# Finer PE waits and interleaved gate logits in the attention phase's tensor-engine rounds

A Trainium2 kernel in raw Bass, reviewed for correctness before it was run.

## The reference

~~~python
import numpy as np
import jax
import jax.numpy as jnp
def _softmax(x, axis=-1):
    return jax.nn.softmax(x, axis=axis)
def _gelu(x):
    return jax.nn.gelu(x, approximate=True)
def _silu(x):
    return jax.nn.silu(x)
def _sigmoid(x):
    return jax.nn.sigmoid(x)
def _layernorm(x, axis=-1, eps=1e-05):
    m = jnp.mean(x, axis=axis, keepdims=True)
    v = jnp.var(x, axis=axis, keepdims=True)
    return (x - m) / jnp.sqrt(v + eps)
def _scatter_add(tgt, idx, src, axis=0):
    return tgt.at[idx].add(src)
def _segment_sum(src, seg, n):
    return jax.ops.segment_sum(src, seg, n)
kernel_name = 'mk_sandwich_d1_jaxref_r4_12094c'
def setup_inputs(seed: int=0):
    np.random.seed(seed)
    _w = jnp.asarray
    def _L0_attn_setup():
        import jax, jax.numpy as jnp
        import numpy as np
        N_HEAD = 16
        HEAD_SIZE = 256
        EMBED = 256
        MULTI_HEAD_SIZE = HEAD_SIZE // N_HEAD
        B, S = (4, 512)
        key = jax.random.key(seed)
        k1, k2, k3, k4 = jax.random.split(key, 4)
        x = jax.random.normal(k1, (B, S, EMBED), dtype=jnp.float32)
        w_qkv = jax.random.normal(k2, (3 * HEAD_SIZE, EMBED), dtype=jnp.float32) * 0.02
        w_proj = jax.random.normal(k3, (EMBED, HEAD_SIZE), dtype=jnp.float32) * 0.02
        b_proj = jax.random.normal(k4, (EMBED,), dtype=jnp.float32) * 0.02
        return {'x': x, 'w_qkv': w_qkv, 'w_proj': w_proj, 'b_proj': b_proj}
    _L0_attn_in = _L0_attn_setup()
    def _L0_ffn_setup():
        import jax, jax.numpy as jnp
        import numpy as np
        E = 16
        F_C = 2.0
        D = 256
        I = 4 * D
        IS = 2 * D
        B, S = (4, 256)
        key = jax.random.key(seed)
        ks = jax.random.split(key, 8)
        w = 0.02
        return {'hidden_states': jax.random.normal(ks[0], (B, S, D), dtype=jnp.float32), 'gate_w': jax.random.normal(ks[1], (E, D), dtype=jnp.float32) * w, 'Wg': jax.random.normal(ks[2], (E, I, D), dtype=jnp.float32) * w, 'Wu': jax.random.normal(ks[3], (E, I, D), dtype=jnp.float32) * w, 'Wd': jax.random.normal(ks[4], (E, D, I), dtype=jnp.float32) * w, 'Sg': jax.random.normal(ks[5], (IS, D), dtype=jnp.float32) * w, 'Su': jax.random.normal(ks[6], (IS, D), dtype=jnp.float32) * w, 'Sd': jax.random.normal(ks[7], (D, IS), dtype=jnp.float32) * w}
    _L0_ffn_in = _L0_ffn_setup()
    _d = {'L0_attn_x': _L0_attn_in['x'], 'L0_attn_w_qkv': _L0_attn_in['w_qkv'], 'L0_attn_w_proj': _L0_attn_in['w_proj'], 'L0_attn_b_proj': _L0_attn_in['b_proj'], 'L0_ffn_gate_w': _L0_ffn_in['gate_w'], 'L0_ffn_Wg': _L0_ffn_in['Wg'], 'L0_ffn_Wu': _L0_ffn_in['Wu'], 'L0_ffn_Wd': _L0_ffn_in['Wd'], 'L0_ffn_Sg': _L0_ffn_in['Sg'], 'L0_ffn_Su': _L0_ffn_in['Su'], 'L0_ffn_Sd': _L0_ffn_in['Sd']}
    _x0 = _d['L0_attn_x']
    _d['L0_attn_x'] = jax.random.normal(jax.random.fold_in(jax.random.key(seed), 1), (8, 1024, 256), dtype=_x0.dtype)
    del _x0
    return _d
def reference(L0_attn_x, L0_attn_w_qkv, L0_attn_w_proj, L0_attn_b_proj, L0_ffn_gate_w, L0_ffn_Wg, L0_ffn_Wu, L0_ffn_Wd, L0_ffn_Sg, L0_ffn_Su, L0_ffn_Sd):
    def _L0_attn_ref(x, w_qkv, w_proj, b_proj):
        import jax, jax.numpy as jnp
        import numpy as np
        N_HEAD = 16
        HEAD_SIZE = 256
        EMBED = 256
        MULTI_HEAD_SIZE = HEAD_SIZE // N_HEAD
        B, S = (4, 512)
        qkv = jnp.einsum('bse,he->bsh', x, w_qkv)
        q, k, v = jnp.split(qkv, 3, axis=-1)
        scale = 1.0 / np.sqrt(MULTI_HEAD_SIZE).astype(np.float32)
        scores = jnp.einsum('bqh,bkh->bqk', q, k) * scale
        probs = jax.nn.softmax(scores, axis=-1)
        out = jnp.einsum('bqk,bkh->bqh', probs, v)
        Bn, Sn, H = out.shape
        out = jnp.swapaxes(out, 1, 2).reshape(Bn, Sn, H)
        out = jnp.einsum('bsh,eh->bse', out, w_proj) + b_proj
        return out
    def _L0_ffn_ref(hidden_states, gate_w, Wg, Wu, Wd, Sg, Su, Sd):
        import jax, jax.numpy as jnp
        import numpy as np
        E = 16
        F_C = 2.0
        D = 256
        I = 4 * D
        IS = 2 * D
        B, S = (4, 256)
        b, s, d = hidden_states.shape
        T = b * s
        C = int(T * F_C / E)
        flat_x = hidden_states.reshape(T, d)
        logits = flat_x @ gate_w.T
        scores = jax.nn.softmax(logits, axis=-1).T
        topk_weight, topk_idx = jax.lax.top_k(scores, C)
        xg = flat_x[topk_idx]
        g = jnp.einsum('ecd,eid->eci', xg, Wg)
        u = jnp.einsum('ecd,eid->eci', xg, Wu)
        h = jax.nn.gelu(g, approximate=False) * u
        eo = jnp.einsum('eci,edi->ecd', h, Wd)
        eo = eo * topk_weight[..., None]
        flat_out = jnp.zeros_like(flat_x).at[topk_idx.reshape(-1)].add(eo.reshape(-1, d))
        out = flat_out.reshape(b, s, d)
        sg = hidden_states @ Sg.T
        su = hidden_states @ Su.T
        shared = jax.nn.gelu(sg, approximate=False) * su @ Sd.T
        return out + shared
    x = L0_attn_x
    x = x + _layernorm(_L0_attn_ref(_layernorm(x, axis=-1), L0_attn_w_qkv, L0_attn_w_proj, L0_attn_b_proj), axis=-1)
    x = x + _layernorm(_L0_ffn_ref(_layernorm(x, axis=-1), L0_ffn_gate_w, L0_ffn_Wg, L0_ffn_Wu, L0_ffn_Wd, L0_ffn_Sg, L0_ffn_Su, L0_ffn_Sd), axis=-1)
    return x
_drawn_inputs = setup_inputs
def setup_inputs(seed=0):
    import zlib
    import numpy as np
    out = dict(_drawn_inputs(seed))
    spreads = {}
    factors = {}
    for name, (base, spread) in spreads.items():
        noise = np.random.default_rng([zlib.crc32(name.encode()), seed]).standard_normal(out[name].shape)
        drawn = base * np.exp(spread * noise) if base else spread * noise
        out[name] = jnp.asarray(drawn.astype(out[name].dtype))
    for name, factor in factors.items():
        out[name] = (out[name] * factor).astype(out[name].dtype)
    return out
~~~

## The kernel before

This version passed the check below.

Parts that the change does not touch are left out, as marked.

~~~python
import itertools
import numpy as np
from contextlib import ExitStack
import concourse.bass as bass
from concourse import mybir
F32 = mybir.dt.float32
F32R = mybir.dt.float32r
BF16 = mybir.dt.bfloat16
I32 = mybir.dt.int32
ALU = mybir.AluOpType
ACT = mybir.ActivationFunctionType
AX = mybir.AxisListType
NB, S, D = 8, 1024, 256
T = NB * S
P = 128
E = 16
CAP = 2 * T // E
I_EXP, I_SH = 4 * D, 2 * D
KD = D // P
NT = S // P
NU = T // 512
ROW = D + E
EPS = 1e-5
XS = 4
GROUPS, GE = 4, 4
NSB = 11
NSD = 2 * NB - NSB
# ... lines 28 to 47 left out
        v.drain()
    if part == 1:
        last = v.scalar_tensor_tensor(shift, mv[:, 0:n, 0], -1.0, y, ALU.mult, ALU.mult)
    return last
def rows_of(dram, b):
    return dram.rearrange("(b h p j) c -> b p h (j c)", b=NB, h=2, p=P)[b]
class Setup:
    def __init__(self, io, c, sem, Y, XNB, xn2T, ps):
        self.io, self.c, self.ps = io, c, ps
        part = lambda t, i: t.rearrange("p a b -> p (a b)")[:, i * KD * D:(i + 1) * KD * D].rearrange("p (k d) -> p k d", k=KD)
        self.raw = {n: part(Y[:, :, :], i) for i, n in enumerate(("wq", "wk", "wv", "wp"))}
        self.mf = part(xn2T[:, :, :], 2)
        n = KD * I_SH
        rows = XNB[:, :, :].rearrange("p a b -> p (a b)")
        self.raw_sh = {"g": rows[:, 0:n], "u": rows[:, n:2 * n], "d": xn2T[:, :, :].rearrange("p a b -> p (a b)")[:, 0:n]}
        self.s_ld = {n: sem("s_ld_" + n) for n in self.raw}
        self.s_sh = {n: sem("s_sh_" + n) for n in self.raw_sh}
        self.s_c, self.s_id = sem("s_c"), sem("s_id")
        self.s_m, self.s_mf = sem("s_m"), sem("s_mf")
        self.s_w, self.s_whi = sem("s_w"), sem("s_whi")
    def sync(self, sp):
        for n in self.raw:
            sp.dma_start(self.raw[n], self.io[n]).then_inc(self.s_ld[n], 16)
        sp.dma_start(self.c.gw[:, :, :], self.io["gate"]).then_inc(self.s_c, 16)
        sp.dma_start(self.c.bias[:, :], self.io["bias"].partition_broadcast(P)).then_inc(self.s_c, 16)
        for w in "gud":
            sp.dma_start(self.raw_sh[w], self.io["s" + w].rearrange("p a n -> p (a n)")).then_inc(self.s_sh[w], 16)
    def pool(self, g):
        ident = self.c.ident[:, :]
        g.memset(ident, 0.0)
        g.drain()
        g.affine_select(out=ident, in_=ident, compare_op=ALU.not_equal, fill=1.0, base=0, pattern=[[-1, P]],
                        channel_multiplier=1).then_inc(self.s_id, 1)
    def tensor(self, pe):
        pe.wait_ge(self.s_ld["wq"], 16)
        pe.wait_ge(self.s_ld["wk"], 16)
        for m in range(KD):
            for k in range(KD):
                i = pe.matmul(self.ps[:, m, 0:D], self.raw["wq"][:, k, m * P:(m + 1) * P], self.raw["wk"][:, k, :],
                              start=(k == 0), stop=(k == KD - 1))
        i.then_inc(self.s_m, 1)
        pe.wait_ge(self.s_id, 1)
        pe.wait_ge(self.s_mf, 1)
    def scalar(self, a):
        a.wait_ge(self.s_m, 1)
        a.activation(self.mf, self.ps[:, 0:KD, 0:D], ACT.Copy, scale=0.25).then_inc(self.s_mf, 1)
    def vector(self, v):
        for n, dst in (("m", self.c.m), ("wv", self.c.wv), ("wp", self.c.wp)):
            if n == "m":
                v.wait_ge(self.s_mf, 1)
                src = self.mf
            else:
                v.wait_ge(self.s_ld[n], 16)
                src = self.raw[n]
            v.tensor_copy(dst[0][:, :, :], src)
            v.drain()
            v.tensor_tensor(dst[1][:, :, :], src, dst[0][:, :, :].bitcast(F32), ALU.subtract).then_inc(self.s_w, 1)
    def shared_hi(self, a, i):
        w = "gud"[i]
        a.wait_ge(self.s_sh[w], 16)
        a.activation(self.c.sw[w][0].rearrange("p a n -> p (a n)"), self.raw_sh[w], ACT.Copy).then_inc(self.s_whi, 1)
    def shared_lo(self, v, i):
        hi, lo = (t.rearrange("p a n -> p (a n)") for t in self.c.sw["gud"[i]])
        v.wait_ge(self.s_whi, i + 1)
        v.tensor_tensor(lo, self.raw_sh["gud"[i]], hi.bitcast(F32), ALU.subtract)
def attention(nc, io, c):
    with ExitStack() as ctx:
        sb = lambda n, s, d=F32: ctx.enter_context(nc.sbuf_tensor(n, s, d))
        pair = lambda n, s: (sb(n + "_hi", s, F32R), sb(n + "_lo", s, F32R))
        X = sb("X", [P, XS, NT, D])
        xn, Y = (c.X1a[:, z, :].rearrange("p (t d) -> p t d", t=NT) for z in range(2))
        xnT = pair("xnT", [P, KD, S])
        tT = pair("tT", [P, KD, S])
        V = pair("V", [P, NT, D])
        Pr = sb("Pr", [P, 2, S])
        PT = pair("PT", [P, 2, NT, P])
        O = pair("O", [P, NT, D])
        XNB = sb("XNB", [P, NT, ROW])
        xn2T = sb("xn2T", [P, KD, S])
        negmax, rowsum, rinv = sb("negmax", [P, NT]), sb("rowsum", [P, NT]), sb("rinv", [P, NT])
        st = [sb(f"st{n}", [P, NT, 6]) for n in range(3)]
        mv = [sb(f"mv{n}", [P, NT, 2]) for n in range(3)]
        rs = [sb(f"rs{n}", [P, NT]) for n in range(3)]
        shift = [sb(f"shift{n}", [P, NT]) for n in range(3)]
        ve, tmp = sb("ve", [P, NT]), sb("tmp", [P, NT])
        gmax, gsum, SM = sb("gmax", [P, NT]), sb("gsum", [P, NT]), sb("SM", [P, NT, E])
        psS = ctx.enter_context(nc.psum_tensor("psS", [P, 4, 512], F32))
        psPT = ctx.enter_context(nc.psum_tensor("psPT", [P, S], F32))
        psO = ctx.enter_context(nc.psum_tensor("psO", [P, 512], F32))
        psL = ctx.enter_context(nc.psum_tensor("psL", [P, 512], F32))
        sem = lambda n: ctx.enter_context(nc.semaphore(n))
        s_x = sem("s_x")
        s_tr, s_xh, s_xl = sem("s_tr"), sem("s_xh"), sem("s_xl")
        s_tt, s_th, s_tl = sem("s_tt"), sem("s_th"), sem("s_tl")
        s_v, s_vh, s_vl = sem("s_v"), sem("s_vh"), sem("s_vl")
        s_y, s_yb = sem("s_y"), sem("s_yb")
        s_tr2, s_n2 = sem("s_tr2"), sem("s_n2")
        s_lg = sem("s_lg")
        s_s, s_max, s_exp, s_ri = sem("s_s"), sem("s_max"), sem("s_exp"), sem("s_ri")
        s_t, s_pth, s_ptl = sem("s_t"), sem("s_pth"), sem("s_ptl")
        s_pv, s_oh, s_ol = sem("s_pv"), sem("s_oh"), sem("s_ol")
        s_r1, s_xn, s_ry, s_yn, s_x1, s_r2, s_xn2 = (sem(n) for n in ("s_r1", "s_xn", "s_ry", "s_yn", "s_x1", "s_r2", "s_xn2"))
        s_sm, s_sme, s_sc = sem("s_sm"), sem("s_sme"), sem("s_sc")
        s_x1st, s_xnst, s_xtst = sem("s_x1st"), sem("s_xnst"), sem("s_xtst")
        setup = Setup(io, c, sem, Y, XNB, xn2T, psS)
        blk = ctx.enter_context(nc.Block())
        def output_bank(i):
            return (psO, psL)[i % 2][:, 0:D]
        class Round:
            def __init__(self, r, attn=True, post=True, gate=True, ln_next=True):
                self.r, self.attn, self.post, self.gate, self.ln_next = r, attn, post, gate, ln_next
        def rounds(eng, body):
            body(Round(0, post=False, gate=False))
            body(Round(1, gate=False))
            body(Round(2))
            with eng.Fori(3, NB - 1) as r:
                body(Round(r))
            body(Round(NB - 1, ln_next=False))
            body(Round(NB, attn=False, ln_next=False))
            body(Round(NB + 1, attn=False, post=False, ln_next=False))
        @blk.sync
        def _(sp):
            def slot(b):
                return X[:, b % XS, :, :].rearrange("p (h j) c -> p h (j c)", h=2)
            sp.dma_start(slot(0), rows_of(io["x"], 0)).then_inc(s_x, 16)
            setup.sync(sp)
            def body(R):
                r = R.r
                if R.ln_next:
                    wait(sp, s_x, 16 * (r + 1))
                    wait(sp, s_x1st, 16 * (r + 2 - XS))
                    sp.dma_start(slot(r + 1), rows_of(io["x"], r + 1)).then_inc(s_x, 16)
                if R.gate:
                    wait(sp, s_n2, 4 * (r - 1))
                    sp.dma_start(io["XN2T"][r - 2], xn2T[:, :, :]).then_inc(s_xtst, 16)
                    wait(sp, s_sc, r - 1)
                    sp.dma_start(rows_of(io["XN"], r - 2),
                                 XNB[:, :, :].rearrange("p (h j) c -> p h (j c)", h=2)).then_inc(s_xnst, 16)
                if R.post:
                    wait(sp, s_x1, 2 * r)
                    sp.dma_start(rows_of(io["out"], r - 1),
                                 slot(r - 1)).then_inc(s_x1st, 16)
            rounds(sp, body)
            sp.wait_ge(s_x1st, 16 * NB)
            sp.wait_ge(s_xtst, 16 * NB)
            sp.dma_start(c.XR0[:, :, :], io["XN2T"][0][:, :, 0:512]).then_inc(c.s_xr0, 16)
            sp.wait_ge(s_xnst, 16 * NB)
            sp.wait_ge(c.s_xr0, 16)
        @blk.tensor
        def _(pe):
            def turn_x(b, ks):
                for k in ks:
                    dk, ht = k % 2, k // 2
                    if dk == 0:
                        wait(pe, s_xn, 2 * b + ht + 1)
                    for j in range(4):
                        i = pe.transpose(psS[:, k, j * P:(j + 1) * P], xn[:, 4 * ht + j, dk * P:(dk + 1) * P], c.ident[:, :])
                    i.then_inc(s_tr, 1)
            setup.tensor(pe)
            turn_x(0, range(4))
            pe.wait_ge(setup.s_w, 3)
            pe.wait_ge(setup.s_c, 32)
            def body(R):
                r = R.r
                if R.gate:
                    wait(pe, s_xn2, 2 * (r - 1))
                    for k in range(4):
                        dk, ht = k % 2, k // 2
                        if R.attn:
                            wait(pe, s_xl, 4 * r + k + 1)
                        for j in range(4):
                            i = pe.transpose(psS[:, k, j * P:(j + 1) * P], XNB[:, 4 * ht + j, dk * P:(dk + 1) * P], c.ident[:, :])
                        i.then_inc(s_tr2, 1)
                if R.post:
                    wait(pe, s_ol, 8 * r)
                    for k in range(4):
                        hm, jp = k // 2, k % 2
                        if R.gate:
                            wait(pe, s_n2, 4 * (r - 2) + k + 1)
                        elif R.attn:
                            wait(pe, s_xl, 4 * r + k + 1)
                        for jj in range(2):
                            for q in range(2):
                                ot = 2 * (2 * jp + jj) + q
                                i = mm3(pe, psS[:, k, jj * D:(jj + 1) * D],
                                        O[0][:, ot, hm * P:(hm + 1) * P], O[1][:, ot, hm * P:(hm + 1) * P],
                                        c.wp[0][:, q, :], c.wp[1][:, q, :], q == 0, q == 1)
                        i.then_inc(s_y, 1)
                if R.gate:
                    wait(pe, s_n2, 4 * (r - 1))
                    wait(pe, s_sm, r - 2)
                    wait(pe, s_ol, 8 * r if R.attn else 8 * NB)
                    for t in range(NT):
                        for k in range(KD):
                            i = pe.matmul(psL[:, t * E:(t + 1) * E], xn2T[:, k, t * P:(t + 1) * P], c.gw[:, k, :],
                                          start=(k == 0), stop=(k == KD - 1))
                    i.then_inc(s_lg, 1)
                if R.attn:
                    wait(pe, s_xl, 4 * (r + 1))
                    if R.post:
                        wait(pe, s_yb, 4 * r)
                    for k in range(4):
                        m, h = k % 2, k // 2
                        for kk in range(KD):
                            w = [c.m[z][:, kk, m * P:(m + 1) * P] for z in (0, 1)]
                            x = [xnT[z][:, kk, h * 512:(h + 1) * 512] for z in (0, 1)]
                            i = mm3(pe, psS[:, k, :], w[0], w[1], x[0], x[1], kk == 0, kk == KD - 1)
                        i.then_inc(s_tt, 1)
                if R.attn:
                    for k in range(4):
                        wait(pe, s_tl, 4 * r + k + 1)
                        for t2 in range(2):
                            t = 2 * k + t2
                            for kk in range(KD):
                                w = [xnT[z][:, kk, t * P:(t + 1) * P] for z in (0, 1)]
                                i = mm3(pe, psS[:, k, t2 * D:(t2 + 1) * D], w[0], w[1],
                                        c.wv[0][:, kk, :], c.wv[1][:, kk, :], kk == 0, kk == KD - 1)
                        i.then_inc(s_v, 1)
                    for step in range(NT + 2):
                        i0, i1, i2 = step, step - 1, step - 2
                        if i0 < NT:
                            b = 2 * (i0 % 2)
                            if i0 < 2:
                                wait(pe, s_vl, 4 * r + 2 * i0 + 2)
                            else:
                                wait(pe, s_exp, 8 * r + i0 - 1)
                            for n in range(2):
                                for kk in range(KD):
                                    w = [tT[z][:, kk, i0 * P:(i0 + 1) * P] for z in (0, 1)]
                                    x = [xnT[z][:, kk, n * 512:(n + 1) * 512] for z in (0, 1)]
                                    i = mm3(pe, psS[:, b + n, :], w[0], w[1], x[0], x[1], kk == 0, kk == KD - 1)
                            i.then_inc(s_s, 1)
                        if R.ln_next and i0 >= NT:
                            if i0 == NT:
                                wait(pe, s_exp, 8 * r + 7)
                                turn_x(r + 1, (0, 1))
                            else:
                                wait(pe, s_exp, 8 * r + 8)
                                turn_x(r + 1, (2, 3))
                        def turn_p():
                            wait(pe, s_exp, 8 * r + i1 + 1)
                            wait(pe, s_ptl, 2 * (8 * r + i1))
                            for t in range(NT):
                                i = pe.transpose(psPT[:, t * P:(t + 1) * P], Pr[:, i1 % 2, t * P:(t + 1) * P], c.ident[:, :])
                                if t % 4 == 3:
                                    i.then_inc(s_t, 1)
                        def output(ts):
                            if ts[0] == 0:
                                wait(pe, s_ptl, 2 * (8 * r + i2 + 1))
                                wait(pe, s_ol, 8 * r + i2 - 1)
                                if i2 == 1 and R.gate:
                                    wait(pe, s_sm, r - 1)
                                if i2 == 0:
                                    wait(pe, s_vl, 4 * (r + 1))
                            for t in ts:
                                i = mm3(pe, output_bank(i2), PT[0][:, i2 % 2, t, :], PT[1][:, i2 % 2, t, :],
                                        V[0][:, t, :], V[1][:, t, :], t == 0, t == NT - 1)
                            if ts[-1] == NT - 1:
                                i.then_inc(s_pv, 1)
                        if i0 == NT:
                            output(range(NT // 2))
                            turn_p()
                            output(range(NT // 2, NT))
                        else:
                            if 0 <= i1 < NT:
                                turn_p()
                            if i2 >= 0:
                                output(range(NT))
            rounds(pe, body)
        @blk.scalar
        def _(a):
            def normalize(dst, src, n, ts):
                for t in ts:
                    i = a.activation(dst(t), src(t), ACT.Identity, bias=shift[n][:, t:t + 1], scale=rs[n][:, t:t + 1])
                return i
            def norm_x(b, h):
                wait(a, s_r1, b + 1)
                wait(a, s_tr, 4 * b)
                normalize(lambda t: xn[:, t, :], lambda t: X[:, b % XS, t, :], 0, range(4 * h, 4 * h + 4)).then_inc(s_xn, 1)
            def norm_y(r, h):
                wait(a, s_ry, r)
                normalize(lambda t: Y[:, t, :], lambda t: Y[:, t, :], 1, range(4 * h, 4 * h + 4)).then_inc(s_yn, 1)
            def norm_x1(r, ts):
                wait(a, s_r2, r)
                wait(a, s_xnst, 16 * (r - 1))
                i = normalize(lambda t: XNB[:, t, 0:D], lambda t: X[:, (r - 1) % XS, t, :], 2, ts)
                if ts[-1] % 4 == 3:
                    i.then_inc(s_xn2, 1)
            def turned_hi(b, ks):
                for k in ks:
                    dk, ht = k % 2, k // 2
                    wait(a, s_tr, 4 * b + k + 1)
                    a.activation(xnT[0][:, dk, ht * 512:(ht + 1) * 512].rearrange("d (p j) -> d j p", j=4),
                                 psS[:, k, :].rearrange("d (j p) -> d j p", j=4), ACT.Copy).then_inc(s_xh, 1)
            setup.scalar(a)
            for h in range(2):
                norm_x(0, h)
            turned_hi(0, range(4))
            def body(R):
                r = R.r
                if R.gate:
                    wait(a, s_xtst, 16 * (r - 2))
                    wait(a, s_lg, r - 2)
                    for k in range(4):
                        dk, ht = k % 2, k // 2
                        wait(a, s_tr2, 4 * (r - 2) + k + 1)
                        a.activation(xn2T[:, dk, ht * 512:(ht + 1) * 512], psS[:, k, :], ACT.Copy).then_inc(s_n2, 1)
                if R.attn:
                    for k in range(4):
                        m, h = k % 2, k // 2
                        wait(a, s_tt, 4 * r + k + 1)
                        a.activation(tT[0][:, m, h * 512:(h + 1) * 512], psS[:, k, :], ACT.Copy).then_inc(s_th, 1)
                    for k in range(4):
                        wait(a, s_v, 4 * r + k + 1)
                        a.activation(V[0][:, 2 * k:2 * k + 2, :], psS[:, k, :].rearrange("p (t c) -> p t c", t=2),
                                     ACT.Copy).then_inc(s_vh, 1)
                if R.gate:
                    wait(a, s_sm, r - 1)
                    a.activation(SM[:, :, :], SM[:, :, :], ACT.Exp).then_inc(s_sme, 1)
                if R.attn:
                    for step in range(NT + 2):
                        i0, i1, i2 = step, step - 1, step - 2
                        if R.ln_next and step >= NT:
                            turned_hi(r + 1, (0, 1) if step == NT else (2, 3))
                        if 0 <= i1 < NT:
                            wait(a, s_pv, 8 * r + i1 - 1)
                            for h in range(2):
                                wait(a, s_t, 2 * (8 * r + i1) + h + 1)
                                a.activation(PT[0][:, i1 % 2, 4 * h:4 * h + 4, :],
                                             psPT[:, h * 512:(h + 1) * 512].rearrange("p (t c) -> p t c", t=4),
                                             ACT.Copy).then_inc(s_pth, 1)
                        if i0 < NT:
                            wait(a, s_max, 8 * r + i0 + 1)
                            wait(a, s_t, 2 * (8 * r + i0 - 1))
                            b = 2 * (i0 % 2)
                            a.activation(Pr[:, i0 % 2, :], psS[:, b:b + 2, :].rearrange("p a c -> p (a c)"), ACT.Exp,
                                         bias=negmax[:, i0:i0 + 1], accum_out=rowsum[:, i0:i0 + 1]).then_inc(s_exp, 1)
                        if R.post and step in (7, 8):
                            norm_x1(r, (0, 1) if step == 7 else (2, 3))
                        if R.post and step == 9:
                            norm_x1(r, range(4, 8))
                        if i2 >= 0:
                            if i2 == 0:
                                wait(a, s_y, 4 * r)
                            wait(a, s_ri, 8 * r + i2 + 1)
                            wait(a, s_pv, 8 * r + i2 + 1)
                            a.activation(O[0][:, i2, :], output_bank(i2), ACT.Copy, scale=rinv[:, i2:i2 + 1]).then_inc(s_oh, 1)
                        if R.post and step in (3, 4):
                            norm_y(r, step - 3)
                        if isinstance(r, int) and r == 0 and step in (1, 2, 7):
                            setup.shared_hi(a, (1, 2, 7).index(step))
                        if R.ln_next and step in (5, 6):
                            norm_x(r + 1, step - 5)
                elif R.post:
                    norm_y(r, 0)
                    norm_x1(r, range(4))
            rounds(a, body)
        def stats(v, src, n, part):
            if part < 2:
                for t in range(4 * part, 4 * part + 4):
                    i = v.bn_stats(st[n][:, t, :], src(t))
                return i
            if part == 2:
                v.drain()
                for t in range(NT):
                    v.bn_aggr(mv[n][:, t, :], st[n][:, t, :])
                v.drain()
            return layernorm_scale(v, part - 2, mv[n], ve[:, :], rs[n][:, :], shift[n][:, :], tmp[:, :], NT)
        @blk.vector
        def _(v):
            v.wait_ge(s_x, 16)
            for part in range(4):
                i = stats(v, lambda t: X[:, 0, t, :], 0, part)
            i.then_inc(s_r1, 1)
            def turned_lo(b, ks):
                for k in ks:
                    dk, ht = k % 2, k // 2
                    wait(v, s_xh, 4 * b + k + 1)
                    hi = xnT[0][:, dk, ht * 512:(ht + 1) * 512].rearrange("d (p j) -> d j p", j=4)
                    lo = xnT[1][:, dk, ht * 512:(ht + 1) * 512].rearrange("d (p j) -> d j p", j=4)
                    v.tensor_tensor(lo, psS[:, k, :].rearrange("d (j p) -> d j p", j=4), hi.bitcast(F32),
                                    ALU.subtract).then_inc(s_xl, 1)
# ... lines 430 to 432 left out
            def body(R):
                r = R.r
                if R.post:
                    for k in range(4):
                        hm, jp = k // 2, k % 2
                        wait(v, s_y, 4 * (r - 1) + k + 1)
                        t = 4 * hm + 2 * jp
                        v.tensor_tensor(Y[:, t:t + 2, :], psS[:, k, :].rearrange("p (t c) -> p t c", t=2),
                                        c.bias[:, :].unsqueeze(1).to_broadcast([P, 2, D]), ALU.add).then_inc(s_yb, 1)
                if R.attn:
                    for k in range(4):
                        m, h = k % 2, k // 2
# ... lines 445 to 451 left out
                def gate_shift():
                    wait(v, s_lg, r - 1)
                    lg = psL[:, 0:NT * E].rearrange("p (t e) -> p t e", t=NT)
                    v.tensor_reduce(gmax[:, :], lg, AX.X, ALU.max)
                    v.drain()
                    v.tensor_tensor(SM[:, :, :], lg, gmax[:, :].unsqueeze(2).to_broadcast([P, NT, E]),
                                    ALU.subtract).then_inc(s_sm, 1)
                def gate_scores():
                    wait(v, s_sme, r - 1)
# ... lines 461 to 486 left out
                tasks = {}
                if R.post:
                    tasks |= {(0, 1): (ln_y, 0), (1, 0): (ln_y, 1), (2, 0): (ln_y, 2), (2, 1): (ln_y, 3),
                              (5, 0): (ln_x1, 0), (5, 1): (ln_x1, 1), (6, 0): (ln_x1, 2), (6, 1): (ln_x1, 3)}
                if R.ln_next:
                    tasks |= {(3, 0): (ln_next, 0), (3, 1): (ln_next, 1), (4, 0): (ln_next, 2), (4, 1): (ln_next, 3)}
                def task(step, side):
                    if (step, side) in tasks:
                        f, part = tasks[step, side]
                        f(part)
                if R.gate and (R.attn or not R.post):
                    gate_shift()
                for step in range(NT + 3 if R.attn else 0):
                    i0, i1, i3 = step, step - 1, step - 3
                    if i0 < NT:
# ... lines 502 to 505 left out
                    if i3 >= 0:
                        wait(v, s_oh, 8 * r + i3 + 1)
                        v.scalar_tensor_tensor(O[1][:, i3, :], output_bank(i3), rinv[:, i3:i3 + 1], O[0][:, i3, :].bitcast(F32),
                                               ALU.mult, ALU.subtract).then_inc(s_ol, 1)
                    if R.ln_next and NT <= step < NT + 2:
                        turned_lo(r + 1, (0, 1) if step == NT else (2, 3))
# ... lines 512 to 522 left out
                    task(step, 1)
                    if step == 1 and R.gate:
                        gate_scores()
                if not R.attn and not R.post:
                    gate_scores()
                if not R.attn and R.post:
                    def normalize(dst, src, n):
                        v.drain()
# ... lines 531 to 549 left out
                    wait(v, s_xnst, 16 * (r - 1))
                    normalize(lambda t: XNB[:, t, 0:D], lambda t: x[:, t, :], 2).then_inc(s_xn2, 1)
            rounds(v, body)
        @blk.gpsimd
        def _(g):
# ... lines 555 to 560 left out
            def body(R):
                r = R.r
                if R.post:
                    add_x(r, 2 if R.attn else 1)
            rounds(g, body)
SL = 32
NG = NU * E
SC_N = 4 * NG
CW = 64
NCH = SC_N // CW
GCH = NCH // GROUPS
NBIT = 30
class Memory:
    def __init__(self, nc, ctx, prefix):
        self.nc, self.ctx, self.prefix, self.place = nc, ctx, prefix, {}
    def new(self, n, s, d=F32):
        t = self.ctx.enter_context(self.nc.sbuf_tensor(self.prefix + n, s, d))
# ... lines 578 to 591 left out
class TopK:
    COUNTS = [p for s in range(2, 28, 4) for p in (s, s + 1, s + 2, s + 3, s + 3.5) if p >= 3][:NBIT]
    INDEX = {p: i for i, p in enumerate(COUNTS)}
# ... lines 595 to 895 left out
def moe(nc, io, c):
    NI, NJ = I_EXP // P, I_SH // P
# ... lines 898 to 900 left out
    with ExitStack() as ctx:
# ... lines 902 to 907 left out
        XT = [pair(f"XT{i}", [P, KD, 512]) for i in range(2)]
        HF = new("HF", [P, 2, 512])
        H = pair("H", [P, NI + 2, 512])
        OUT = new("OUT", [P, 4, D])
        XG = [new(f"XG{i}", [P, 8, ROW]) for i in range(2)]
        GI = [new(f"GI{i}", [P, 8], I32) for i in range(2)]
        TW = [new(f"TW{i}", [P, 8]) for i in range(2)]
# ... lines 915 to 921 left out
        XR = [c.XR0[:, :, :], mem.over("XR1", [P, KD, 512], F32, "wu1_lo", 4 * KD * I_SH)[:, :, :]]
        XRD = [cut(XG[i // 2], i % 2, KD) for i in (0, 1, 2, 3, 0)]
        XD = [XT[D0 % 2], XT[1 - D0 % 2]] + [[mem.over(f"XD{d}_{w}", [P, KD, 512], F32R, "X1a", 4 * (d * NT * D + z * KD * 512))
                                             for z, w in enumerate(("hi", "lo"))] for d in range(2)] + [XT[D0 % 2]]
        XORDER = list(range(D0)) + [D0 + d for d in (0, 2, 3, 1, 4)]
        xpos = {b: i for i, b in enumerate(XORDER)}
        F = {6: "wd_hi", 7: "wd_lo", 0: "wg1_hi", 1: "wg1_lo", 2: "wu1_hi", 3: "wu1_lo"}
        F = {b: mem.over(f"F{b}", [P, NT, D], F32, n, 0) for b, n in F.items()}
        F |= {b: mem.over(f"F{b}", [P, NT, D], F32, n, 4 * 512 * 4) for b, n in ((4, "H_hi"), (5, "H_lo"))}
        x1_last = [mem.over(f"x1_last{h}", [P, NT // 2, D], F32, f"wu0_{w}", 4 * KD * I_SH) for h, w in enumerate(("hi", "lo"))]
        UNITS = ["e0", "d0", "e5", "e1", "d1", "e2", "e3", "d2", "e4", "d3", "d4"]
        WHERE = {"e0": (0, 0, 8), "e1": (1, 0, 8), "e2": (2, 0, 8), "e3": (3, 0, 8), "e4": (4, 0, 8), "e5": (5, 0, 4),
                 "d0": (5, 4, 4), "d1": (6, 0, 4), "d2": (6, 4, 4), "d3": (7, 0, 4), "d4": (7, 4, 4)}
        BASE = {u: sum(WHERE[x][2] for x in UNITS[:i]) for i, u in enumerate(UNITS)}
        CHAINS = [("e0", "d0"), ("e5", "e1"), ("d1", "e2"), ("e3",), ("d2", "e4"), ("d3",), ("d4",)]
        GROUP = {u: k + 1 for k, us in enumerate(CHAINS) for u in us}
# ... lines 938 to 947 left out
        psG, psU, psX, psD = (ctx.enter_context(nc.psum_tensor("mo_" + n, [P, 2, 512], F32)) for n in ("psG", "psU", "psX", "psD"))
        sem = lambda n: ctx.enter_context(nc.semaphore("mo_" + n))
# ... lines 950 to 995 left out
        def _(pe):
# ... lines 997 to 1055 left out
            def down(b):
# ... lines 1057 to 1059 left out
                n, last = its[b], b == NBLK - 1
                if not last:
                    wait_lo(pe, b, n - 3)
                if is_e(b):
# ... lines 1064 to 1106 left out
        def _(a):
# ... lines 1108 to 1145 left out
            def shared_w_hi(i):
# ... lines 1147 to 1150 left out
                a.activation(dsw[w][0].rearrange("p k n -> p (k n)"), draw[w], ACT.Copy).then_inc(s_dhi, 1)
            def normalize(u, ts):
                wait(a, s_r, GROUP[u])
                for t in ts:
                    z = BASE[u] + t
                    i = a.activation(tile(u, t), tile(u, t), ACT.Identity, bias=shift[:, z:z + 1], scale=rs[:, z:z + 1])
                if ts[-1] == WHERE[u][2] - 1:
                    i.then_inc(s_n, 1)
            def step(b, it):
# ... lines 1160 to 1163 left out
                a.activation(HF[:, it % 2, :], psG[:, it % 2, :], ACT.Gelu).then_inc(s_gelu, 1)
                if s and not (b >= D0 and it == 2):
                    part_hi(*before(b, it, 1))
                if is_b(b):
# ... lines 1168 to 1249 left out
        def _(v):
# ... lines 1251 to 1270 left out
            def shared_w_lo(i):
                w = "gud"[i]
                wait(v, s_dhi, i + 1)
                v.tensor_tensor(dsw[w][1].rearrange("p k n -> p (k n)"), draw[w], dsw[w][0].rearrange("p k n -> p (k n)").bitcast(F32),
                                ALU.subtract).then_inc(s_dlo, 1)
            def stats(u, ts):
                wait(v, s_f[u], 16)
                for t in ts:
                    v.bn_stats(st[:, BASE[u] + t, :], tile(u, t))
            def add_tiles(d):
# ... lines 1281 to 1287 left out
            def aggregate(u):
# ... lines 1289 to 1291 left out
                i.then_inc(s_ag, 1)
            def normalize(u, ts):
                wait(v, s_r, GROUP[u])
                for t in ts:
                    z = BASE[u] + t
                    i = v.tensor_scalar(tile(u, t), tile(u, t), rs[:, z:z + 1], shift[:, z:z + 1], ALU.mult, ALU.add)
# ... lines 1298 to 1408 left out
        def _(sp):
            acc = io["ACC"].rearrange("(n h p j) d -> (n h) p (j d)", n=NB, h=2, p=P)
            joined = lambda t: t.rearrange("p j d -> p (j d)")
            def load_x(b):
# ... lines 1413 to 1427 left out
            sp.wait_ge(topk.s_zero, 1)
            for b in range(NSB, 2 * NB):
                sp.dma_start(acc[b], topk.zero[:, :]).then_inc(topk.s_zst, 16)
            for b in range(E0):
# ... lines 1432 to 1462 left out
            for h in range(2):
                sp.dma_start(joined(x1_last[h][:, :, :]), rows_of(io["out"], NB - 1)[:, h, :]).then_inc(s_x1, 16)
            for s in (s_whi["d"], s_wlo["d"]):
                sp.wait_ge(s, 4 * E)
# ... lines 1467 to 1486 left out
            for k in range(4):
                sp.wait_ge(s_nv, k + 2)
                u, t = ("d3", "d4")[k // 2], 2 * (k % 2)
                sp.dma_start(rows_of(io["out"], NB - 1)[:, k // 2, t * D:(t + 2) * D], joined(tiles(u, t, 2))).then_inc(s_out2, 16)
            sp.wait_ge(s_out2, 16 * 4)
        @blk.gpsimd
        def _(g):
# ... lines 1494 to 1552 left out
            ORDER = ["e0", "d0", "e5", "e1", "d1", "e2", "e3", "d2"]
# ... lines 1554 to 1606 left out
def build(nc, io):
    with ExitStack() as ctx:
# ... lines 1609 to 1620 left out
        c.s_xr0 = ctx.enter_context(nc.semaphore("s_xr0"))
        with ExitStack() as inner:
            sa = lambda n, s, d=F32: inner.enter_context(nc.sbuf_tensor(n, s, d))
# ... lines 1624 to 1628 left out
def layouts(i):
# ... lines 1630 to 1633 left out
    return {
        "x": np.ascontiguousarray(a["L0_attn_x"].reshape(T, D)),
        "wq": tiles(wqkv[0:D]), "wk": tiles(wqkv[D:2 * D]), "wv": tiles(wqkv[2 * D:].T), "wp": tiles(a["L0_attn_w_proj"].T),
        "bias": np.ascontiguousarray(a["L0_attn_b_proj"]),
        "gate": tiles(a["L0_ffn_gate_w"].T),
        "wg": etiles(a["L0_ffn_Wg"]), "wu": etiles(a["L0_ffn_Wu"]), "wd": etiles(a["L0_ffn_Wd"]),
        "sg": tiles(a["L0_ffn_Sg"].T), "su": tiles(a["L0_ffn_Su"].T), "sd": tiles(a["L0_ffn_Sd"].T),
    }
def kernel(**inputs):
# ... lines 1643 to 1646 left out
    io = {n[:-3]: nc.dram_tensor(n, v.shape, mybir.dt.from_np(v.dtype), kind="ExternalInput").ap() for n, v in arrays.items()}
    io["out"] = nc.dram_tensor("out_dram", (T, D), F32, kind="ExternalOutput").ap()
    for n, shape, dt in (("XN", (T, ROW), F32), ("XN2T", (NB, P, KD, S), F32), ("ACC", (T, D), F32),
                         ("LIST", (E, CAP), I32)):
        io[n] = nc.dram_tensor(n, shape, dt).ap()
    build(nc, io)
    r = run(nc, [arrays], core_ids=[0])
    return r.results[0]["out_dram"].reshape(NB, S, D)
~~~

## The change

The change removes stalls on the tensor engine at the head of each attention round. The transposes of the normalised rows wait for the half they read, rather than for both halves. Each `tT` bank waits for the evacuation of its own `psS` bank, rather than for all four. The gate logits are cut into four pairs of tiles and issued between the `tT` groups, so PE has other work while banks are freed.

~~~diff
--- before.py
+++ after.py
@@ -209,11 +209,11 @@
             pe.wait_ge(setup.s_c, 32)
             def body(R):
                 r = R.r
                 if R.gate:
-                    wait(pe, s_xn2, 2 * (r - 1))
                     for k in range(4):
                         dk, ht = k % 2, k // 2
+                        wait(pe, s_xn2, 2 * (r - 2) + ht + 1)
                         if R.attn:
                             wait(pe, s_xl, 4 * r + k + 1)
                         for j in range(4):
                             i = pe.transpose(psS[:, k, j * P:(j + 1) * P], XNB[:, 4 * ht + j, dk * P:(dk + 1) * P], c.ident[:, :])
@@ -232,28 +232,34 @@
                                 i = mm3(pe, psS[:, k, jj * D:(jj + 1) * D],
                                         O[0][:, ot, hm * P:(hm + 1) * P], O[1][:, ot, hm * P:(hm + 1) * P],
                                         c.wp[0][:, q, :], c.wp[1][:, q, :], q == 0, q == 1)
                         i.then_inc(s_y, 1)
-                if R.gate:
-                    wait(pe, s_n2, 4 * (r - 1))
-                    wait(pe, s_sm, r - 2)
-                    wait(pe, s_ol, 8 * r if R.attn else 8 * NB)
-                    for t in range(NT):
+                def logits(ts):
+                    if ts[0] == 0:
+                        wait(pe, s_n2, 4 * (r - 1))
+                        wait(pe, s_sm, r - 2)
+                        wait(pe, s_ol, 8 * r if R.attn else 8 * NB)
+                    for t in ts:
                         for k in range(KD):
                             i = pe.matmul(psL[:, t * E:(t + 1) * E], xn2T[:, k, t * P:(t + 1) * P], c.gw[:, k, :],
                                           start=(k == 0), stop=(k == KD - 1))
-                    i.then_inc(s_lg, 1)
+                    if ts[-1] == NT - 1:
+                        i.then_inc(s_lg, 1)
+                if R.gate and not R.attn:
+                    logits(range(NT))
                 if R.attn:
                     wait(pe, s_xl, 4 * (r + 1))
-                    if R.post:
-                        wait(pe, s_yb, 4 * r)
                     for k in range(4):
                         m, h = k % 2, k // 2
+                        if R.post:
+                            wait(pe, s_yb, 4 * (r - 1) + k + 1)
                         for kk in range(KD):
                             w = [c.m[z][:, kk, m * P:(m + 1) * P] for z in (0, 1)]
                             x = [xnT[z][:, kk, h * 512:(h + 1) * 512] for z in (0, 1)]
                             i = mm3(pe, psS[:, k, :], w[0], w[1], x[0], x[1], kk == 0, kk == KD - 1)
                         i.then_inc(s_tt, 1)
+                        if R.gate:
+                            logits((2 * k, 2 * k + 1))
                 if R.attn:
                     for k in range(4):
                         wait(pe, s_tl, 4 * r + k + 1)
                         for t2 in range(2):
~~~

## The check

The check is the build for the chip, then a run in the instruction-level simulator with its race detector on. The run must end, and the outputs must be finite and agree with the reference within bounds. The ways it can end:

A. it passes
B. a data race: two accesses to the same memory (SBUF, PSUM or DRAM) that nothing orders, a PSUM bank conflict among them
C. a semaphore race: a wait that different increments can meet, or an increment or clear that is not ordered with a wait and can change what the wait sees
D. deadlock or hang: instructions wait on each other for ever, whether the build finds the cycle, the simulator stops, or the run times out
E. NaN or inf turns up in an output or on the way
F. wrong values: finite, but they differ from the reference by more than the check allows
G. a read of memory that was never written or still holds another tile's data, or an access out of bounds
H. the build refuses the kernel: no space, an operand or instruction that the hardware rules do not allow, or a check of the builder such as low-precision accumulation
I. the chip stops the program with an error

## The review, before the run

**Per-bank `s_yb`, psS.** DVE evacuates bank k and increments `s_yb` once per k, four per post round starting at r = 1. The new `wait(pe, s_yb, 4 * (r - 1) + k + 1)` is therefore exactly the release of bank k. `tT` group k writes only `psS[:, k, :]`. DVE is the only visible producer and the four arrive in order. PE may write bank 0 while DVE reads bank 3, but those are different banks. Safe.

**Logits in psL.** The first piece, `ts == (0, 1)`, carries all three waits.
- `s_n2 >= 4(r-1)`: all of `xn2T` is written.
- `s_sm >= r-2`: the previous logits have been read.
- `s_ol >= 8r`: the last odd output has left psL.

Pieces 2 to 4 follow in PE order. The interleaved `tT` matmuls go to psS, another tensor. Each logits tile closes its `start`/`stop` pair before the next opens, so no open group in psL loses its written-bits. That matters because the Trainium skill's "PSUM — Partial Sum Buffer" page says a first matmul clears the bits over the whole bank. `s_lg` still gets one increment per gate round, on tiles 6 and 7. Rounds NB and NB+1 take `logits(range(NT))`, as before.

**Deadlock.** `tT` group 0 now comes ahead of the logits. It needs `s_xl` from the previous round and `s_yb` from the `y` matmuls already issued. ACT's `s_n2` work needs only earlier PE transposes, `s_lg >= r-2` and `s_xtst`. DVE reaches `gate_shift` after the `tT` and V work, and PE issues the last logits before V. No cycle.

**`xn2T` reuse.** ACT's overwrite still waits `s_lg >= r-2` and the store's `s_xtst`. Safe.

**Half-wise `s_xn2`, steady rounds.** For r = 1..NB-1, ACT alone increments it: after tile 3 at step 8 and after tile 7 at step 9. In round r+1 the wait becomes `2(r-1)+1` for half 0 and `2(r-1)+2` for half 1. One in-order producer makes "first increment" mean "half 0". Safe.

**Half-wise `s_xn2`, the tail. This place deserves the least trust.** Round NB = 8 has `attn=False`, and there the normalisation of batch 7 is split between two engines.
- ACT runs `norm_x1(r, range(4))`. Its list ends in tile 3, so it gives one increment.
- DVE runs `normalize(lambda t: XNB[:, t, 0:D], ...).then_inc(s_xn2, 1)`, which must be the other half, tiles 4 to 7.

Seven earlier rounds leave the count at 14, and these two increments bring it to 16.

The old wait in round 9 was `2 * (r - 1)` = 16, which needs both, so their order did not matter. The new wait for k = 0 and 1 is `2 * (9 - 2) + 0 + 1` = 15. Either engine's increment meets it.

Nothing shown orders the two. ACT waits on `s_r2` and `s_xnst`. DVE waits on `s_xnst` just before its normalisation, and neither waits for the other's half. The Trainium skill's "Trainium Architecture — The Big Picture" page says engines run in parallel and synchronise only through semaphores.

DVE can well be first. ACT cannot start until DVE has published the statistics, and its four activations with pointer scale and bias are slower than four DVE scalar operations. PE would then transpose `XNB` tiles 0 to 3 while ACT is still replacing batch 6's rows. PE reaches the wait early, having only one batch's transposes, projection and logits in round 8.

The k = 2 and 3 wait of 16 is sound, but it comes after the k = 0 transposes have been issued. Lines 531 to 549 are hidden. Only a DVE wait on ACT's completion there would save it, and the old threshold needed none.

The primary fault is a threshold that two unordered increments can meet. The racing read of `XNB` is its consequence, so a data-race report is the nearest alternative.

A 6%, B 25%, C 62%, D 2%, E 1%, F 3%, G 1%, H 0%, I 0%.
Forecast: C.

## The result

The version failed with a semaphore race.

~~~text
SemaphoreRace: PE (I-3164) waits for semaphore $132 s_xn2 >= 15, which can be met by DVE (I-5714) (incremented it to 15) and also by Activation (I-4198) (incremented it to 16): on hardware the wait may pass after either.
~~~

## The repair

A later version passed the same check. Against the failing version:

~~~diff
--- before.py
+++ after.py
@@ -206,19 +206,19 @@
             setup.tensor(pe)
             turn_x(0, range(4))
             pe.wait_ge(setup.s_w, 3)
             pe.wait_ge(setup.s_c, 32)
             def body(R):
                 r = R.r
                 if R.gate:
                     for k in range(4):
                         dk, ht = k % 2, k // 2
-                        wait(pe, s_xn2, 2 * (r - 2) + ht + 1)
+                        wait(pe, s_xn2, 2 * (r - 2) + ht + 1 if R.attn else 2 * (r - 1))
                         if R.attn:
                             wait(pe, s_xl, 4 * r + k + 1)
                         for j in range(4):
                             i = pe.transpose(psS[:, k, j * P:(j + 1) * P], XNB[:, 4 * ht + j, dk * P:(dk + 1) * P], c.ident[:, :])
                         i.then_inc(s_tr2, 1)
                 if R.post:
                     wait(pe, s_ol, 8 * r)
                     for k in range(4):
                         hm, jp = k // 2, k % 2
~~~

## Why

**The fault.** The changed line is `wait(pe, s_xn2, 2 * (r - 2) + ht + 1)`. It reads the semaphore as a position: an odd count means half 0 of `XNB` is ready, and an even count means both halves are. That holds only if half 0's increment is ordered before half 1's, as it is when ACT alone makes both.

Counting `s_xn2` over the rounds:
- Rounds 1 to 7 have `attn` and `post` true. ACT alone increments, in `norm_x1`, once after tile 3 (step 8) and once after tile 7 (step 9). Seven rounds give 14.
- Round 8 is `Round(NB, attn=False, ln_next=False)`. ACT runs `norm_x1(r, range(4))`, whose last tile is 3, so it increments once. DVE, under `if not R.attn and R.post`, runs `normalize(lambda t: XNB[:, t, 0:D], lambda t: x[:, t, :], 2).then_inc(s_xn2, 1)` and increments once. The count ends at 16.
- Round 9 has `post=False` and adds nothing.

PE consumes these last two increments in round 9. For k = 0 and 1, `ht` is 0 and the threshold is 2 * 7 + 0 + 1 = 15. That is 14 plus one increment from either engine.

No visible line makes DVE's increment wait for ACT's. ACT waits for `s_r2` and `s_xnst`. Just before its own normalisation DVE waits for `s_xnst`.

The message states this count. PE waits for "s_xn2 >= 15", DVE "incremented it to 15", and Activation "incremented it to 16". In that run DVE's half came first, so the count of 15 did not mean that ACT's half was ready. The value 15 arises only in round 9, because round 8 asks for 13 and 14.

The version before waited for `2 * (r - 1)` = 16 in round 9. That needs both increments, so their order did not matter.

**The repair.** The single changed line is `wait(pe, s_xn2, 2 * (r - 2) + ht + 1 if R.attn else 2 * (r - 1))`. In round 9 the threshold is 16 for every k. Only 16 increments exist, so the wait cannot pass until ACT and DVE have both finished their halves. This is a cure: PE's transposes in round 9 now come after every write of normalised rows to `XNB`.

The condition also covers round 8, where the threshold goes from 13 and 14 to 14 throughout. That part was not needed for this fault, since ACT made both of those increments in order in round 7. Limiting the condition to round 9 should serve as well, but it was not run.

Rounds 2 to 7 keep the half-wise wait. The per-bank `s_yb` wait and the interleaved `logits` calls are untouched by the repair. The repaired version passed with all of them in place, so they have nothing to do with the failure.

**Not settled.** The message names one PE wait. Both k = 0 and k = 1 ask for 15, and the instruction number does not say which of them it is. Why DVE finished first is not shown. No separate data race on `XNB` was reported, and no comparison of the failing version's outputs is shown.

## On a chip

Yes, it could do harm. If DVE's increment arrives first, PE may transpose tiles 0 to 3 of `XNB` before ACT has normalised them, so batch 7's first half would get wrong `xn2T` columns and gate logits, and nothing in the code shown would report it. This rests on the code and on the Trainium skill's page "Trainium Architecture — The Big Picture", which says engines run in parallel and are ordered only by semaphores; no chip run is shown.

## The review in hindsight

The review forecast C and named the right wait, round and value. The deciding step was to list every producer of `s_xn2` round by round, instead of stopping at the steady rounds, where ACT alone makes a half-wise count valid. That showed the split in round 8, and the arithmetic "`2 * (9 - 2) + 0 + 1` = 15. Either engine's increment meets it" is the tool's message in other words.

It also chose rightly between B and C. It took the threshold that two increments can meet as the primary fault and the read of `XNB` as its consequence.

One step rested on less than it suggested. The claim that ACT's activations "are slower than four DVE scalar operations" was not worked out with numbers. The verdict did not need it, because two unordered increments are enough whichever comes first.

## What to carry to other kernels

When a wait for a whole total is loosened to a partial count, list every instruction that increments that semaphore, in every round, the peeled first and last ones included. A wait for a partial count shows that a particular piece of work is done only if the count cannot be reached without that work's increment. Where two unordered engines each add one, look at a wait for the sum of both, and check that neither engine can run ahead and make up the sum alone; a semaphore for each engine is another way (not run here).
